# A change to a kernel

A Trainium2 kernel in raw Bass. Each change is traced through the code before it is run; then its result is given, and at the end why.

## The inputs

The reference program's inputs, by name, type and shape:

~~~text
L0_attn_x: float32 [2, 1024, 512]
L0_attn_log_decay: float32 [16]
L0_attn_Wq: float32 [512, 512]
L0_attn_Wk: float32 [512, 512]
L0_attn_Wv: float32 [512, 512]
L0_attn_Wo: float32 [512, 512]
L0_attn_Wg1: float32 [512, 32]
L0_attn_Wg2: float32 [32, 512]
L0_attn_norm_w: float32 [512]
L0_ffn_W1: float32 [2048, 512]
L0_ffn_W2: float32 [512, 2048]
L0_ffn_W3: float32 [2048, 512]
L1_attn_z: float32 [4, 512, 512]
L1_attn_W_bc: float32 [128, 512]
L1_attn_W_dt: float32 [512, 64]
L1_attn_b_dt: float32 [512]
L1_attn_A_log: float32 [512, 32]
L1_attn_D_param: float32 [512]
L1_ffn_w_gate_up: float32 [4096, 512]
L1_ffn_w_down: float32 [512, 2048]
~~~

## The kernel

This version passes the check below. Parts that the changes do not touch are left out, as marked.

~~~python
from contextlib import ExitStack
import concourse.bass as bass
from concourse import mybir
F32 = mybir.dt.float32
F32R = mybir.dt.float32r
BF16 = mybir.dt.bfloat16
I32 = mybir.dt.int32
ALU = mybir.AluOpType
ACT = mybir.ActivationFunctionType
P = 128
D = 512
KD = D // P
BATCH, SEQ = 2, 1024
TOK = BATCH * SEQ
TT = 512
NT = TOK // TT
TILES_PER_SEQ = SEQ // TT
HID = 2048
NH, HD = 16, 32
HPT = P // HD
CH = 128
CPT = TT // CH
NS = 32
RK = 64
EPS = 1e-5
# ... lines 26 to 31 stand in the diff
CW = C_EPS + 1
def bcast(ap, shape):
    return ap.to_broadcast(shape)
class Prog:
    def __init__(self, nc, ctx):
        self.nc, self.ctx = nc, ctx
    def sb(self, name, shape, dt=F32):
        return self.ctx.enter_context(self.nc.sbuf_tensor(name, shape, dt))
    def ps(self, name, shape, dt=F32):
        return self.ctx.enter_context(self.nc.psum_tensor(name, shape, dt))
    def sem(self, name):
        return self.nc.alloc_semaphore(name)
def three_passes(pe, out, w_hi, w_lo, x_hi, x_lo, first, last):
# ... lines 45 to 118 stand in the diff
        wg2 = p.sb("wg2", [HD, D])
        dmask = p.sb("decay_st", [P, HPT, KD, CH])
        qdec = p.sb("q_decay", [P, KD, CH])
        kdec = p.sb("k_decay", [P, D])
        cdec = p.sb("chunk_decay", [P, KD])
        xh = p.sb("attn_x_hi", [P, KD, TT], F32R)
        xl = p.sb("attn_x_lo", [P, KD, TT], F32R)
        qT = p.sb("qT", [P, KD, TT])
        kT = p.sb("kT", [P, KD, TT])
        v = p.sb("v", [P, CPT, D])
# ... lines 129 to 150 stand in the diff
        s_at, s_dt = p.sem("proj_taken_by_act"), p.sem("proj_taken_by_dve")
        s_g1p, s_g1 = p.sem("g1_product"), p.sem("g1_ready")
        s_qd = p.sem("qd_ready")
        s_sc, s_pr = p.sem("scores_done"), p.sem("probs_ready")
        s_o, s_og = p.sem("o_done"), p.sem("og_ready")
        s_u, s_um, s_us, s_st = (p.sem(n) for n in ("update_done", "update_masked", "state_scaled", "state_ready"))
# ... lines 157 to 165 stand in the diff
        class Round:
            def __init__(self, prev, items):
                self.prev, self.t, self.items = prev, prev + 1, items
                first = items is FIRST
                self.base = 0 if first else len(NEXT) * prev + len(FIRST)
                self.base_d = 0 if first else by_dve(NEXT) * prev + by_dve(FIRST)
                self.base_a = 0 if first else (len(NEXT) - by_dve(NEXT)) * prev + len(FIRST) - by_dve(FIRST)
            def at(self, name):
                return self.items.index(name)
            def done(self, name, m):
                return self.base + self.at(name) + m + 1
            def taken(self, i):
                n = by_dve(self.items[:i + 1])
                if by_dve(self.items[i:i + 1]):
                    return s_dt, self.base_d + n + CREDITS
                return s_at, self.base_a + i + 1 - n
            def out(self, name, m):
                return self.taken(self.at(name) + m)
        def rounds(eng, body):
            body(Round(-1, FIRST))
            with eng.Fori(0, NT - 1) as prev:
                body(Round(prev, NEXT))
            body(Round(NT - 1, TAIL))
# ... lines 189 to 203 stand in the diff
                        if i < 2:
                            pe.wait_ge(s_dt, rd.base_d + i - 1 + CREDITS)
                        else:
                            pe.wait_ge(*rd.taken(i - 2))
                        return proj[:, i % 2]
                    def project(name, w, m, hi, lo):
                        out = bank(rd.at(name) + m)
                        for k in range(KD):
                            mm = three_passes(pe, out, aw_hi[:, w, k, m * P:(m + 1) * P],
                                              aw_lo[:, w, k, m * P:(m + 1) * P],
                                              hi[:, k, :], lo[:, k, :], k == 0, k == KD - 1)
                        mm.then_inc(s_pj, 1)
                    def norms():
                        pe.wait_ge(s_sq, t)
                        for m in range(KD):
                            out = bank(rd.at("norm") + m)
                            pe.matmul(out, const[:, C_HEAD:C_HEAD + P], sq[:, m, :]).then_inc(s_pj, 1)
                    def outputs():
# ... lines 222 to 238 stand in the diff
                        for k in range(KD):
                            mm = three_passes(pe, out, xh[:, k, cs], xl[:, k, cs],
                                              aw_hi[:, 2, k, :], aw_lo[:, 2, k, :], k == 0, k == KD - 1)
# ... lines 242 to 247 stand in the diff
                    mm.then_inc(s_g1p, 1)
                    pe.wait_ge(s_g1, t + 1)
                    for m in range(KD):
                        out = bank(rd.at("gate") + m)
# ... lines 252 to 257 stand in the diff
                        for m in range(KD):
                            mm = pe.transpose(out[:, m * P:(m + 1) * P], kT[:, m, c * CH:(c + 1) * CH],
                                              const[:, C_ID:C_ID + P])
                        mm.then_inc(s_pj, 1)
                    for c in range(CPT):
                        n = CPT * t + c
                        cs = slice(c * CH, (c + 1) * CH)
                        for j in range(HPT):
                            r = slice(j * HD, (j + 1) * HD)
                            if not (items is FIRST and c == 0):
                                pe.wait_ge(s_pr, HPT * n)
                            for m in range(KD):
                                mm = pe.matmul(scores[:, j, m, :], kT[r, m, cs], qT[r, m, cs])
                            mm.then_inc(s_sc, 1)
# ... lines 272 to 278 left out
                        pe.wait_ge(*rd.out("kT", c))
                        if not (items is FIRST and c == 0):
                            pe.wait_ge(s_um, n)
                        for m in range(KD):
                            mm = pe.matmul(u_ps[:, m, :], kd[:, c, m * P:(m + 1) * P], v[:, c, m * P:(m + 1) * P])
                        mm.then_inc(s_u, 1)
                        for j in range(HPT):
                            pe.wait_ge(s_pr, HPT * n + j + 1)
                            for m in range(KD):
                                h = m * HPT + j
                                mm = pe.matmul(o_ps[j * HD:(j + 1) * HD, m, :], v[:, c, h * HD:(h + 1) * HD],
                                               pr[:, j, m, :], start=False, stop=True, skip_group_check=True,
                                               tile_position=(0, j * HD))
                        mm.then_inc(s_o, 1)
# ... lines 293 to 312 stand in the diff
                        for m in range(KD):
# ... lines 314 to 330 stand in the diff
                        act.copy(xh[:, :, :], x[:, :, bass.ts(t, TT)]).then_inc(s_xh, 1)
                    if items is not FIRST:
                        act.wait_ge(s_og, CPT * t)
                        act.activation(sq[:, :, :], og[:, :, :], ACT.Square).then_inc(s_sq, 1)
                    if items is TAIL:
# ... lines 336 to 359 stand in the diff
                dve.memset(st[:, :, :], 0.0).then_inc(s_zero, 1)
                dve.memset(live[:, :], -1).then_inc(s_zero, 1)
# ... lines 362 to 373 stand in the diff
                    if items is not FIRST:
                        dve.wait_ge(s_og, CPT * t)
                        for m in range(KD):
                            dve.wait_ge(s_sd, KD * rd.prev + m + 1)
                            dve.scalar_tensor_tensor(out=on[:, m, :], in0=og[:, m, :], scalar=nw[:, m:m + 1],
                                                     in1=sd[:, m % 2], op0=ALU.mult, op1=ALU.mult).then_inc(s_on, 1)
                        dve.wait_ge(s_oh, t)
                        dve.tensor_tensor(onl[:, :, :], on[:, :, :], onh[:, :, :].bitcast(F32),
                                          ALU.subtract).then_inc(s_ol, 1)
                        for m in range(KD):
                            dve.wait_ge(s_pj, rd.done("wo", m))
                            xt = x[:, m, bass.ts(rd.prev, TT)]
                            dve.tensor_tensor(xt, xt, proj[:, (rd.at("wo") + m) % 2], ALU.add).then_inc(s_dt, 1)
                    if items is TAIL:
                        return
                    dve.wait_ge(*rd.out("q", KD - 1))
# ... lines 390 to 393 left out
                    dve.wait_ge(s_st, (CPT + 1) * t)
# ... lines 395 to 398 left out
                    for c in range(CPT):
                        dve.wait_ge(s_pj, rd.done("kT", c))
                        dve.tensor_tensor(kd[:, c, :], proj[:, (rd.at("kT") + c) % 2], kdec[:, :], ALU.mult)\
                           .then_inc(s_dt, 1)
                    dve.wait_ge(s_st, (CPT + 1) * t + 1)
                    for c in range(CPT):
                        n = CPT * t + c
                        for j in range(HPT):
                            dve.wait_ge(s_sc, HPT * n + j + 1)
                            dve.tensor_tensor(pr[:, j], scores[:, j], dmask[:, j], ALU.mult).then_inc(s_pr, 1)
# ... lines 409 to 417 left out
                        dve.tensor_tensor(st[:, :, :], st[:, :, :], um[:, :, :], ALU.add).then_inc(s_st, 1)
                        dve.wait_ge(s_o, n + 1)
                        dve.wait_ge(*rd.out("gate", KD - 1))
                        dve.tensor_tensor(og[:, :, c * CH:(c + 1) * CH], o_ps[:, :, :],
                                          sig[:, :, c * CH:(c + 1) * CH], ALU.mult).then_inc(s_og, 1)
                        dve.wait_ge(s_st, n + t + 2)
                rounds(dve, body)
def ffn_phase(nc, const, tag, x, w13_d, w2_d, out=None):
    with ExitStack() as ctx:
# ... lines 427 to 433 left out
        w2h = p.sb(f"{tag}_w2_hi", [P, 2, HC, D], F32R)
# ... lines 435 to 440 left out
        sd = p.sb(f"{tag}_rstd", [P, TT])
        gate = p.ps(f"{tag}_gate", [P, TT])
# ... lines 443 to 446 left out
        s_r13, s_r2, s_wh, s_w13l, s_w2l = (p.sem(f"{tag}_{n}") for n in (
            "w13_in", "w2_in", "w_hi", "w13_lo", "w2_lo"))
        s_gu, s_s, s_h, s_hh, s_hl, s_y, s_add = (p.sem(f"{tag}_{n}") for n in (
            "gate_up_done", "silu_done", "h_done", "h_hi", "h_lo", "y_done", "y_added"))
        s_m, s_c, s_q, s_v, s_ln, s_r, s_x, s_xh, s_xl, s_o = (p.sem(f"{tag}_{n}") for n in (
# ... lines 452 to 456 left out
        with nc.Block() as block:
            @block.sync
            def _(sp):
                with sp.Fori(0, NG) as g:
                    sp.wait_ge(s_w13l, g)
                    sp.dma_start(raw13[:, :, :, :].rearrange("p a k n -> p (a k n)"), w13_d[:, g, :]).then_inc(s_r13, 16)
                    sp.wait_ge(s_w2l, g)
                    sp.dma_start(raw2[:, :, :].rearrange("p c d -> p (c d)"), w2_d[:, g, :]).then_inc(s_r2, 16)
                if out is not None:
                    for t in range(NT):
                        sp.wait_ge(s_x, AFTER + t + 1)
                        sp.dma_start(out[:, :, t * TT:(t + 1) * TT], x[:, :, t * TT:(t + 1) * TT]).then_inc(s_o, 16)
                    sp.wait_ge(s_o, 16 * NT)
            @block.gpsimd
            def _(pool):
                with pool.Fori(0, NG // 2) as gp:
                    for slot in range(2):
                        g = gp * 2 + slot
                        pool.wait_ge(s_wh, 2 * g + 1)
                        pool.tensor_tensor(w13l[:, slot], raw13[:, :, :, :], w13h[:, slot].bitcast(F32),
                                           ALU.subtract).then_inc(s_w13l, 1)
                        pool.wait_ge(s_wh, 2 * g + 2)
                        pool.tensor_tensor(w2l[:, slot], raw2[:, :, :], w2h[:, slot].bitcast(F32),
                                           ALU.subtract).then_inc(s_w2l, 1)
            @block.tensor
            def _(pe):
                def average(bank, src):
                    for k in range(KD):
                        mm = pe.matmul(bank[:, :], const[:, C_MEAN:C_MEAN + P], src(k),
# ... lines 486 to 498 left out
                def gate_up(g, t, c, slot):
                    q = (g * NT + t) * HC + c
                    pe.wait_ge(s_h, q + HC)
                    for a, bank in ((0, gate), (1, up)):
                        for k in range(KD):
                            cs = slice(c * P, (c + 1) * P)
                            mm = three_passes(pe, bank[:, :], w13h[:, slot, a, k, cs], w13l[:, slot, a, k, cs],
                                              xh[:, k, tok(t)], xl[:, k, tok(t)], k == 0, k == KD - 1)
                    mm.then_inc(s_gu, 1)
                def down(g, t, c, slot):
# ... lines 509 to 512 left out
                    for m in range(KD):
                        ms = slice(m * P, (m + 1) * P)
                        mm = three_passes(pe, y[:, m], w2h[:, slot, c, ms], w2l[:, slot, c, ms],
                                          hh[:, c], hl[:, c], c == 0, c == HC - 1)
                    mm.then_inc(s_y, 1)
# ... lines 518 to 570 left out
            def _(act):
# ... lines 572 to 643 left out
            def _(dve):
# ... lines 645 to 651 left out
                def scale(i, t):
# ... lines 653 to 667 left out
                def add(g, t):
# ... lines 669 to 711 left out
def scan_prepare_phase(nc, const, x, sel, feat, a, delta, du, parts, sel_d, wbc_d, wdt_d, fp_d):
    with ExitStack() as ctx:
# ... lines 714 to 731 left out
        with nc.Block() as block:
            @block.sync
            def _(sp):
                sp.dma_start(wbc[:, :, :, :], wbc_d).then_inc(s_in, 16)
                sp.dma_start(wdt[:, :], wdt_d).then_inc(s_in, 16)
                sp.dma_start(feat[:, :], fp_d[:, 0:2 * KD]).then_inc(s_in, 16)
                sp.dma_start(a[:, :, :], fp_d[:, 2 * KD:].rearrange("p (k n) -> p k n", k=KD)).then_inc(s_in, 16)
                sp.dma_start(sel[:, :, :], sel_d).then_inc(s_in, 16)
                sp.wait_ge(s_in, 80)
            @block.tensor
            def _(pe):
                pe.wait_ge(s_in, 80)
                def project(t, s, done):
                    pe.wait_ge(s_r, 2 * done)
                    pe.wait_ge(s_sp, 2 * done)
                    for i in range(2):
                        for k in range(KD):
                            mm = pe.matmul(bc[:, s, i], wbc[:, k, i, :], x[:, k, bass.ts(t, TT)],
                                           start=(k == 0), stop=(k == KD - 1))
                        mm.then_inc(s_bc, 1)
                def step_size(t, s, done):
                    pe.wait_ge(s_r, 2 * t + 2)
                    for m in range(KD):
                        pe.wait_ge(s_re, KD * done + (m + 1 if s else 0))
                        pe.matmul(dt[:, m], wdt[:, m * P:(m + 1) * P], rank[:, s]).then_inc(s_dt, 1)
                tiles(pe, [project, step_size])
            @block.scalar
            def _(act):
                act.wait_ge(s_in, 80)
                act.activation(a[:, :, :], a[:, :, :], ACT.Exp).then_inc(s_a, 1)
                act.wait_ge(s_a, 1)
                act.mul(a[:, :, :], a[:, :, :], -1.0).then_inc(s_a, 1)
                def ranks(t, s, done):
                    act.wait_ge(s_bc, 2 * t + 2)
                    act.wait_ge(s_dt, KD * done)
                    for i in range(2):
                        act.copy(rank[i * RH:(i + 1) * RH, s], bc[P - RH:P, s, i]).then_inc(s_r, 1)
                def magnitude(t, s, done):
                    act.wait_ge(s_de, done)
                    for m in range(KD):
                        act.wait_ge(s_dt, KD * t + m + 1)
                        act.activation(soft[:, s, m, :], dt[:, m], ACT.Abs, bias=bdt[:, m:m + 1]).then_inc(s_ab, 1)
                def exponent(t, s, done):
                    act.wait_ge(s_ab, KD * t + KD)
                    act.activation(soft[:, s], soft[:, s], ACT.Exp, scale=-1.0).then_inc(s_so, 1)
                def logarithm(t, s, done):
                    act.wait_ge(s_so, 2 * done + s + 1)
                    act.activation(soft[:, s], soft[:, s], ACT.Ln, bias=1.0).then_inc(s_so, 1)
                tiles(act, [ranks, magnitude, exponent, logarithm])
                act.wait_ge(s_a, 2)
            @block.vector
            def _(dve):
# ... lines 784 to 815 left out
            def _(pool):
                with pool.Fori(0, NT) as t:
                    pool.wait_ge(s_de, t + 1)
                    pool.tensor_tensor(du[:, :, bass.ts(t, TT)], delta[:, :, bass.ts(t, TT)],
                                       x[:, :, bass.ts(t, TT)], ALU.mult).then_inc(s_du, 1)
def scan_phase(nc, const, x, sel, feat, a, delta, du, parts):
    HF = KD // 2
    SEGS = TILES_PER_SEQ * 2
    Q = 4
    with ExitStack() as ctx:
# ... lines 826 to 839 left out
        s_b, s_c, s_bs, s_da, s_db, s_h, s_hl, s_hc, s_y, s_yt, s_yo, s_z, s_ga, s_gp = (p.sem(f"scan_{n}") for n in names)
# ... lines 841 to 859 left out
        with nc.Block() as block:
            @block.tensor
            def _(pe):
                def spread_b(st, u):
                    pe.wait_ge(s_bs, st.s - 2 + 1 + C_BS)
                    pe.matmul(b_ps[:, u % 2], sel[:, st.n, :], parts[:, 0, bass.ts(st.t, TT)]).then_inc(s_b, 1)
                def spread_c(st, u):
                    pe.wait_ge(s_hc, st.s - 2 + 1 + C_HC)
                    pe.matmul(c_ps[:, u % 2], sel[:, st.n, :], parts[:, 1, bass.ts(st.t, TT)]).then_inc(s_c, 1)
                def sum_states(s, u, start):
                    pe.wait_ge(s_hc, s + 1 + C_HC)
                    for f in range(HF):
                        mm = pe.matmul(y[:, f], const[:, C_ID:C_ID + P], hc[:, u % 2, f, :],
                                       start=start, stop=True, skip_group_check=True)
                    mm.then_inc(s_y, 1)
                def body(st, u):
                    if not (st.known and st.n == 0):
                        start = st.known and st.n == 1
                        if start:
                            pe.wait_ge(s_yo, HF * (SEGS * st.b + st.seg))
                        sum_states(st.s - 1, u - 1, start)
                    spread_c(st.after(1), u + 1)
                    spread_b(st.after(Q), u)
# ... lines 883 to 891 left out
            def _(act):
                def take_b(st, u):
                    act.wait_ge(s_b, st.s + 1)
                    act.wait_ge(s_db, st.s - Q + 1 + C_DB)
                    act.copy(bs[:, u % Q], b_ps[:, u % 2]).then_inc(s_bs, 1)
                def decays(st, f):
                    m = HF * st.half + f
                    act.wait_ge(s_h, HF * (st.s - 1) + f + 1 + C_H)
                    if st.known:
                        act.sem_inc(s_ga, 1)
                    act.activation(da[:, f], delta[:, m, bass.ts(st.t, TT)], ACT.Exp,
                                   scale=a[:, m, bass.ds(st.n, 1)]).then_inc(s_da, 1)
                def keep(s, u, half, n):
                    act.wait_ge(s_h, HF * s + HF + C_H)
                    act.copy(hlast[:, HF * half:HF * (half + 1), bass.ds(n, 1)],
                             hs[:, u % 2, :, TT - 1:TT]).then_inc(s_hl, 1)
                def body(st, u):
                    decays(st, 0)
                    take_b(st.after(2), u + 2)
                    decays(st, 1)
                    if not (st.known and st.n == 0):
                        keep(st.s - 1, u - 1, st.half, st.n - 1)
                zero = Step(0, 0, 0, True)
                for k in range(2):
                    take_b(zero.after(k), k)
                with act.Fori(0, BATCH) as b:
                    for seg in range(SEGS):
                        steps(act, b, seg, body)
                        keep(SEGS * NS * b + NS * (seg + 1) - 1, 1, seg % 2, NS - 1)
            @block.gpsimd
            def _(pool):
                pool.sem_inc(s_bs, C_BS)
                pool.sem_inc(s_db, C_DB)
                def body(st, u):
                    pool.wait_ge(s_bs, st.s + 1 + C_BS)
                    pool.wait_ge(s_h, HF * (st.s - Q + 1) + C_H)
                    pool.sem_inc(s_gp, 1)
                    pool.tensor_tensor(db[:, u], du[:, HF * st.half:HF * (st.half + 1), bass.ts(st.t, TT)],
                                       bs[:, u].unsqueeze(1).to_broadcast([P, HF, TT]),
                                       ALU.mult).then_inc(s_db, 1)
                with pool.Fori(0, BATCH) as b:
                    for seg in range(SEGS):
                        steps(pool, b, seg, body)
            @block.vector
            def _(dve):
                dve.sem_inc(s_hl, C_HL)
                dve.sem_inc(s_hc, C_HC)
                dve.sem_inc(s_h, C_H)
                def scan(st, u, f):
                    m = HF * st.half + f
                    dve.wait_ge(s_da, HF * st.s + f + 1)
                    dve.tensor_tensor_scan(hs[:, u % 2, f, :], da[:, f], db[:, u, f, :],
                                           hlast[:, m, bass.ds(st.n, 1)], ALU.mult, ALU.add).then_inc(s_h, 1)
# ... lines 945 to 950 left out
                def leave(b, seg):
                    done = SEGS * b + seg
                    dve.wait_ge(s_y, NS * (done + 1))
                    for f in range(HF):
                        m = HF * (seg % 2) + f
                        xt = x[:, m, bass.ts(TILES_PER_SEQ * b + seg // 2, TT)]
                        dve.wait_ge(s_yo, HF * done)
                        dve.scalar_tensor_tensor(out=tmp[:, f], in0=xt, scalar=dpar[:, m:m + 1], in1=y[:, f],
                                                 op0=ALU.mult, op1=ALU.add).then_inc(s_yt, 1)
                    for f in range(HF):
                        m = HF * (seg % 2) + f
                        xt = x[:, m, bass.ts(TILES_PER_SEQ * b + seg // 2, TT)]
                        dve.wait_ge(s_yt, HF * done + f + 1)
                        dve.tensor_tensor(xt, xt, tmp[:, f], ALU.add).then_inc(s_yo, 1)
                def body(st, u):
                    dve.wait_ge(s_db, st.s + 1 + C_DB)
                    dve.wait_ge(s_hl, st.s - 1 + C_HL)
                    dve.wait_ge(s_hc, st.s - 1 + C_HC)
                    scan(st, u, 0)
                    if not (st.known and st.n == 0):
                        if not (st.known and st.n == 1 and st.seg == 0):
                            dve.wait_ge(s_y, st.s - 2)
                        else:
                            dve.wait_ge(s_y, SEGS * NS * st.b)
                        times_c(st.s - 1, u - 1)
                    scan(st, u, 1)
                    if st.known and st.n == 1 and st.seg > 0:
                        leave(st.b, st.seg - 1)
                with dve.Fori(0, BATCH) as b:
                    dve.wait_ge(s_hl, SEGS * NS * b + C_HL)
                    dve.memset(hlast[:, :, :], 0.0).then_inc(s_z, 1)
                    dve.wait_ge(s_z, b + 1)
                    for seg in range(SEGS):
                        if seg >= 2:
                            dve.wait_ge(s_hl, SEGS * NS * b + NS * (seg - 1) + C_HL)
                        steps(dve, b, seg, body)
                        last = SEGS * NS * b + NS * (seg + 1) - 1
                        dve.wait_ge(s_y, last - 1)
                        times_c(last, 1)
                    leave(b, SEGS - 1)
# ... lines 991 to 1007 stand in the diff
            sel = q.sb("selectors", [3 * NS, NS, P], BF16)
            feat = q.sb("scan_feat", [P, 2 * KD])
            a = q.sb("a_neg", [P, KD, NS])
            delta, du = q.sb("delta", [P, KD, TOK]), q.sb("delta_x", [P, KD, TOK])
            bc_parts = q.sb("bc_parts", [3 * NS, 2, TOK + TT], BF16)
            scan_prepare_phase(nc, const, x, sel, feat, a, delta, du, bc_parts, sel_d, wbc_d, wdt_d, fp_d)
            scan_phase(nc, const, x, sel, feat, a, delta, du, bc_parts)
        ffn_phase(nc, const, "ffn1", x, w13b, w2b, out)
def kernel(**inputs):
    import ml_dtypes
    import numpy as np
    import concourse.bacc as bacc
    from concourse.bass_utils import run_bass_kernel_spmd
    def rows(w):
        return np.ascontiguousarray(w.reshape(w.shape[0] // P, P, w.shape[1]).transpose(1, 0, 2))
# ... lines 1023 to 1028 left out
    const = np.zeros((P, CW), f)
# ... lines 1030 to 1032 left out
    had = np.ones((1, 1))
    while len(had) < P:
        had = np.block([[had, had], [had, -had]])
# ... lines 1036 to 1038 left out
    const[:, C_POS:C_POS + P] = i[None] + 1
    const[:, C_BD:C_BD + P] = i[:, None] // HD == i[None] // HD
    const[:, C_REV] = CH - 1 - i
    const[:, C_M1] = -(i >= NS).astype(f)
    const[:, C_M2] = -(i >= 2 * NS).astype(f)
    const[:, C_EPS] = EPS
    sel = np.zeros((3 * NS, NS, P), ml_dtypes.bfloat16)
    for s in range(NS):
        sel[s::NS, s] = 1
    ld = n["L0_attn_log_decay"]
    wbc = n["L1_attn_W_bc"].T
    wb, wc = wbc[:, RK:RK + NS], wbc[:, RK + NS:]
# ... lines 1051 to 1057 stand in the diff
        "ld_cols": np.ascontiguousarray(np.broadcast_to(np.repeat(ld, HD), (P, D))),
        "wg1": rows(n["L0_attn_Wg1"]),
        "wg2": np.ascontiguousarray(n["L0_attn_Wg2"]),
        "norm_w": np.ascontiguousarray(n["L0_attn_norm_w"].reshape(KD, P).T),
        "w13a": grouped(n["L0_ffn_W1"].T, n["L0_ffn_W3"].T),
        "selectors": sel,
        "wbc": rows(np.concatenate([wb, wb, wb, wbc[:, :RK // 2], wc, wc, wc, wbc[:, RK // 2:RK]], axis=1))
        .reshape(P, KD, 2, P),
        "wdt": np.ascontiguousarray(n["L1_attn_W_dt"].T),
        "scan_feat": np.concatenate([n["L1_attn_b_dt"].reshape(KD, P).T, n["L1_attn_D_param"].reshape(KD, P).T,
                                     rows(n["L1_attn_A_log"]).reshape(P, KD * NS)], axis=1),
        "w13b": grouped(n["L1_ffn_w_gate_up"][:HID].T, n["L1_ffn_w_gate_up"][HID:].T),
# ... lines 1070 to 1079 left out
~~~

## The check

Each version is built for the chip and then run in the instruction-level simulator with its race detector on. The run must end, and the outputs must be finite and agree with the reference within bounds. A version can fail by a data race, a semaphore race, a deadlock, NaN or inf, wrong values, a read of memory that it has not written, or a refusal by the build. The simulator fills memory that was never written with NaN and refuses most reads of bytes that still belong to an earlier tile.

## Change 1, to the kernel above

~~~diff
--- before.py
+++ after.py
@@ -26,6 +26,9 @@
 GW = 256
 NG = HID // GW
 HC = GW // P
+NC = HID // P
+SW = 64
+NSL = D // SW
 C_ID, C_MEAN, C_HEAD, C_HAD, C_DIFF, C_MASK, C_POS, C_BD = (i * P for i in range(8))
 C_REV = 8 * P
 C_M1, C_M2, C_EPS = C_REV + 1, C_REV + 2, C_REV + 3
@@ -45,74 +48,12 @@
     pe.matmul(out, w_hi, x_hi, start=first, stop=False)
     pe.matmul(out, w_hi, x_lo, start=False, stop=False)
     return pe.matmul(out, w_lo, x_hi, start=False, stop=last)
-def hadamard_phase(nc, const, w2n, aw_hi, aw_lo, w2h, cn, aw, x_dram, x, s_x):
-    NC = HID // P
-    STAGES = NC.bit_length() - 1
+def attention_phase(nc, const, x, cn, x_dram, aw_d, ld_tok, ld_feat, ld_cols, wg1_d, wg2_d, nw_d, w2n, w2h):
     with ExitStack() as ctx:
         p = Prog(nc, ctx)
-        a = p.sb("had_a", [P, NC, D])
-        b = p.sb("had_b", [P, NC, D])
-        aw_raw = p.sb("attn_w_raw", [P, 1, KD, D])
-        acc = p.ps("had_acc", [P, 4, D])
-        bufs = [a, b]
-        s_const, s_w2, s_aw = p.sem("const_in"), p.sem("w2_in"), p.sem("attn_w_in")
-        s_stage = p.sem("had_stage_done")
-        s_mm = p.sem("had_product_done")
-        s_ev = p.sem("had_scaled")
-        s_hi, s_lo = p.sem("attn_w_hi"), p.sem("attn_w_lo")
-        s_out = p.sem("w2h_stored")
-        last = bufs[STAGES % 2]
-        other = bufs[(STAGES + 1) % 2]
-        with nc.Block() as block:
-            @block.sync
-            def _(sp):
-                sp.dma_start(a[:, :, :], w2n).then_inc(s_w2, 16)
-                sp.dma_start(const[:, :], cn).then_inc(s_const, 16)
-                for t in range(NT):
-                    sp.dma_start(x[:, :, t * TT:(t + 1) * TT], x_dram[:, :, t * TT:(t + 1) * TT]).then_inc(s_x[t], 16)
-                for i in range(4):
-                    sp.wait_ge(s_lo, i)
-                    sp.dma_start(aw_raw[:, 0], aw[i]).then_inc(s_aw, 16)
-                for c in range(0, NC, 4):
-                    sp.wait_ge(s_ev, c + 4)
-                    sp.dma_start(w2h[:, c:c + 4, :], other[:, c:c + 4, :]).then_inc(s_out, 16)
-                sp.wait_ge(s_out, 16 * (NC // 4))
-            @block.vector
-            def _(dve):
-                dve.wait_ge(s_w2, 16)
-                for s in range(STAGES):
-                    h = 1 << s
-                    src = bufs[s % 2][:, :, :].rearrange("p (g two h) d -> p g two (h d)", two=2, h=h)
-                    dst = bufs[(s + 1) % 2][:, :, :].rearrange("p (g two h) d -> p g two (h d)", two=2, h=h)
-                    if s:
-                        dve.wait_ge(s_stage, 2 * s)
-                    dve.tensor_tensor(dst[:, :, 0], src[:, :, 0], src[:, :, 1], ALU.add).then_inc(s_stage, 1)
-                    dve.tensor_tensor(dst[:, :, 1], src[:, :, 0], src[:, :, 1], ALU.subtract).then_inc(s_stage, 1)
-            @block.tensor
-            def _(pe):
-                pe.wait_ge(s_stage, 2 * STAGES)
-                pe.wait_ge(s_const, 16)
-                for c in range(NC):
-                    if c >= 4:
-                        pe.wait_ge(s_ev, c - 3)
-                    pe.matmul(acc[:, c % 4], const[:, C_HAD:C_HAD + P], last[:, c, :]).then_inc(s_mm, 1)
-            @block.scalar
-            def _(act):
-                for i in range(4):
-                    act.wait_ge(s_aw, 16 * (i + 1))
-                    act.copy(aw_hi[:, i], aw_raw[:, 0]).then_inc(s_hi, 1)
-                for c in range(NC):
-                    act.wait_ge(s_mm, c + 1)
-                    act.mul(other[:, c, :], acc[:, c % 4], float(HID) ** -0.5).then_inc(s_ev, 1)
-            @block.gpsimd
-            def _(pool):
-                for i in range(4):
-                    pool.wait_ge(s_hi, i + 1)
-                    pool.tensor_tensor(aw_lo[:, i], aw_raw[:, 0], aw_hi[:, i].bitcast(F32), ALU.subtract)\
-                        .then_inc(s_lo, 1)
-def attention_phase(nc, const, x, s_x, aw_hi, aw_lo, ld_tok, ld_feat, ld_cols, wg1_d, wg2_d, nw_d):
-    with ExitStack() as ctx:
-        p = Prog(nc, ctx)
+        aw_hi = p.sb("attn_w_hi", [P, 4, KD, D], F32R)
+        aw_lo = p.sb("attn_w_lo", [P, 4, KD, D], F32R)
+        had = [p.sb("had_a", [P, NC, SW]), p.sb("had_b", [P, NC, SW])]
         small = p.sb("attn_small", [P, NH + KD + KD + 1])
         ldt, ldf, nw = small[:, 0:NH], small[:, NH:NH + KD], small[:, NH + KD:NH + 2 * KD]
         wg1 = p.sb("wg1", [P, KD, HD])
@@ -129,22 +70,25 @@
         kd = p.sb("k_decayed", [P, CPT, D])
         qd = p.sb("q_decayed", [P, KD, TT])
         live = p.sb("state_live", [P, NT], I32)
-        sig = p.sb("gate_sigmoid", [P, KD, TT])
+        sig = p.sb("gate_sigmoid_or_og", [P, KD, TT])
         pr = p.sb("probs", [P, HPT, KD, CH])
-        og = p.sb("o_gated", [P, KD, TT])
         g1 = p.sb("g1", [HD, TT])
         st = p.sb("state", [P, KD, CH])
         um = p.sb("state_update", [P, KD, CH])
         sd = p.sb("head_rstd", [P, 2, TT])
         sq = pr[:, :, :, :].rearrange("p a b c -> p a (b c)")
-        on = og
+        on = og = sig
+        raws = [kd[:, :, :], pr[:, :, :, :].rearrange("p a b c -> p a (b c)")]
         onh, onl = xh, xl
         scores = p.ps("scores", [P, HPT, KD, CH])
         o_ps = p.ps("o_ps", [P, KD, CH])
         u_ps = p.ps("u_ps", [P, KD, CH])
         proj = p.ps("proj", [P, 2, TT])
         g1_ps = o_ps[0:HD, :, :].rearrange("p m c -> p (m c)")
-        s_sm = p.sem("attn_small_in")
+        s_sm, s_const, s_aw = p.sem("attn_small_in"), p.sem("const_in"), [p.sem(f"attn_w{i}_in") for i in range(4)]
+        s_x = [p.sem(f"x_in{t}") for t in range(NT)]
+        s_wh, s_wl = p.sem("attn_w_hi_ready"), p.sem("attn_w_lo_ready")
+        s_w2, s_bf, s_had, s_w2h = (p.sem(n) for n in ("w2_in", "butterflies", "w2_transformed", "w2h_stored"))
         s_dexp, s_dm = p.sem("decay_exp"), p.sem("decay_masked")
         s_xh, s_xl = p.sem("attn_xh"), p.sem("attn_xl")
         s_pj = p.sem("proj_done")
@@ -157,9 +101,14 @@
         s_sq, s_sd, s_on = (p.sem(n) for n in ("squares", "head_rstd_ready", "on_ready"))
         s_zero, s_go = p.sem("attn_cleared"), p.sem("attn_go_pool")
         s_oh, s_ol = p.sem("on_hi"), p.sem("on_lo")
-        FIRST = ["q"] * KD + ["k"] * KD + ["v"] * CPT + ["gate"] * KD + ["kT"] * CPT
-        NEXT = ["q"] * KD + ["norm"] * KD + ["k"] * KD + ["v"] * CPT + ["gate"] * KD + ["wo"] * KD + ["kT"] * CPT
+        FIRST = (["q"] * KD + ["k"] * KD + ["had0"] * 2 + ["v"] * CPT + ["gate"] * KD + ["had1"] * 2
+                 + ["kT"] * CPT)
+        NEXT = (["q"] * KD + ["norm"] * KD + ["k"] * KD + ["had0"] * 2 + ["v"] * CPT + ["gate"] * KD
+                + ["wo"] * KD + ["had1"] * 2 + ["kT"] * CPT)
         TAIL = ["norm"] * KD + ["wo"] * KD
+        STAGES = NC.bit_length() - 1
+        BF = 2 * STAGES
+        assert STAGES % 2 == 0 and NSL == 2 * NT
         def by_dve(items):
             return sum(n in ("kT", "wo") for n in items)
         CREDITS = 2
@@ -189,15 +138,43 @@
         with nc.Block() as block:
             @block.sync
             def _(sp):
+                def load_x(t):
+                    sp.dma_start(x[:, :, t * TT:(t + 1) * TT], x_dram[:, :, t * TT:(t + 1) * TT]).then_inc(s_x[t], 16)
+                def load_w(i):
+                    if i >= 2:
+                        sp.wait_ge(s_wl, i - 1)
+                    sp.dma_start(raws[i % 2], aw_d[i]).then_inc(s_aw[i], 16)
+                load_w(0)
+                load_x(0)
+                load_w(1)
                 sp.dma_start(ldt, ld_tok).then_inc(s_sm, 16)
                 sp.dma_start(ldf, ld_feat).then_inc(s_sm, 16)
                 sp.dma_start(nw, nw_d).then_inc(s_sm, 16)
                 sp.dma_start(kdec[:, :], ld_cols).then_inc(s_sm, 16)
                 sp.dma_start(wg1[:, :, :], wg1_d).then_inc(s_sm, 16)
                 sp.dma_start(wg2[:, :], wg2_d).then_inc(s_sm, 16)
+                sp.dma_start(const[:, :], cn).then_inc(s_const, 16)
+                load_w(2)
+                load_w(3)
+                def body(rd):
+                    if rd.items is TAIL:
+                        return
+                    for i in range(2):
+                        j = 2 * rd.t + i
+                        if i:
+                            sp.wait_ge(s_pj, rd.done("had0", 1))
+                        elif rd.items is NEXT:
+                            sp.wait_ge(s_pj, rd.base - CPT)
+                        sp.dma_start(had[0][:, :, :].rearrange("p c d -> p (c d)"), w2n[:, j, :]).then_inc(s_w2, 16)
+                        sp.wait_ge(s_had, 2 * j + 2)
+                        sp.dma_start(w2h[:, :, bass.ts(j, SW)], had[1][:, :, :]).then_inc(s_w2h, 16)
+                    if rd.items is FIRST:
+                        for t in range(1, NT):
+                            load_x(t)
+                rounds(sp, body)
+                sp.wait_ge(s_w2h, 16 * NSL)
             @block.tensor
             def _(pe):
-                pe.wait_ge(s_sm, 96)
                 def body(rd):
                     t, items = rd.t, rd.items
                     def bank(i):
@@ -222,17 +199,33 @@
                         pe.wait_ge(s_ol, t)
                         for m in range(KD):
                             project("wo", 3, m, onh, onl)
+                    def transform(i):
+                        pe.wait_ge(s_bf, BF * (2 * t + i) + BF)
+                        for half in range(2):
+                            out = bank(rd.at(f"had{i}") + half)
+                            for c in range(NC // 2):
+                                mm = pe.matmul(out[:, c * SW:(c + 1) * SW], const[:, C_HAD:C_HAD + P],
+                                               had[0][:, half * (NC // 2) + c, :])
+                            mm.then_inc(s_pj, 1)
                     if items is TAIL:
                         norms()
                         outputs()
                         return
+                    if items is FIRST:
+                        pe.wait_ge(s_wl, 1)
                     pe.wait_ge(s_xl, t + 1)
                     for m in range(KD):
                         project("q", 0, m, xh, xl)
                     if items is NEXT:
                         norms()
+                    if items is FIRST:
+                        pe.wait_ge(s_wl, 2)
                     for m in range(KD):
                         project("k", 1, m, xh, xl)
+                    if items is FIRST:
+                        pe.wait_ge(s_const, 16)
+                        pe.wait_ge(s_wl, 3)
+                    transform(0)
                     for c in range(CPT):
                         out = bank(rd.at("v") + c)
                         cs = slice(c * CH, (c + 1) * CH)
@@ -242,6 +235,8 @@
                         mm.then_inc(s_pj, 1)
                     if items is NEXT:
                         pe.wait_ge(s_og, CPT * t)
+                    else:
+                        pe.wait_ge(s_sm, 96)
                     for k in range(KD):
                         mm = pe.matmul(g1_ps, wg1[:, k, :], x[:, k, bass.ts(t, TT)],
                                        start=(k == 0), stop=(k == KD - 1))
@@ -252,6 +247,7 @@
                         pe.matmul(out, wg2[:, m * P:(m + 1) * P], g1[:, :]).then_inc(s_pj, 1)
                     if items is NEXT:
                         outputs()
+                    transform(1)
                     pe.wait_ge(*rd.out("v", CPT - 1))
                     for c in range(CPT):
                         out = bank(rd.at("kT") + c)
@@ -293,20 +289,23 @@
                 rounds(pe, body)
             @block.scalar
             def _(act):
-                act.wait_ge(s_sm, 96)
-                for j in range(HPT):
+                def weight_high(i):
+                    act.wait_ge(s_aw[i], 16)
+                    act.copy(aw_hi[:, i], raws[i % 2]).then_inc(s_wh, 1)
+                def decays():
+                    act.wait_ge(s_sm, 96)
+                    act.wait_ge(s_const, 16)
+                    for j in range(HPT):
+                        for m in range(KD):
+                            h = m * HPT + j
+                            act.activation(dmask[:, j, m, :], const[:, C_DIFF:C_DIFF + P], ACT.Exp,
+                                           scale=ldt[:, h:h + 1]).then_inc(s_dexp, 1)
                     for m in range(KD):
-                        h = m * HPT + j
-                        act.activation(dmask[:, j, m, :], const[:, C_DIFF:C_DIFF + P], ACT.Exp,
-                                       scale=ldt[:, h:h + 1]).then_inc(s_dexp, 1)
-                for m in range(KD):
-                    act.activation(qdec[:, m, :], const[:, C_POS:C_POS + P], ACT.Exp,
-                                   scale=ldf[:, m:m + 1]).then_inc(s_dexp, 1)
-                act.activation(kdec[:, :], kdec[:, :], ACT.Exp,
-                               scale=const[:, C_REV:C_REV + 1]).then_inc(s_dexp, 1)
-                act.activation(cdec[:, :], ldf, ACT.Exp, scale=float(CH)).then_inc(s_dexp, 1)
-                for t in range(NT):
-                    act.wait_ge(s_x[t], 16)
+                        act.activation(qdec[:, m, :], const[:, C_POS:C_POS + P], ACT.Exp,
+                                       scale=ldf[:, m:m + 1]).then_inc(s_dexp, 1)
+                    act.activation(kdec[:, :], kdec[:, :], ACT.Exp,
+                                   scale=const[:, C_REV:C_REV + 1]).then_inc(s_dexp, 1)
+                    act.activation(cdec[:, :], ldf, ACT.Exp, scale=float(CH)).then_inc(s_dexp, 1)
                 def body(rd):
                     t, items = rd.t, rd.items
                     def take(name, out, f):
@@ -314,17 +313,30 @@
                             act.wait_ge(s_pj, rd.done(name, m))
                             act.activation(out[:, m, :], proj[:, (rd.at(name) + m) % 2], f).then_inc(s_at, 1)
                     def head_rstd():
-                        for m in range(KD):
-                            act.wait_ge(s_pj, rd.done("norm", m))
-                            act.wait_ge(s_on, KD * rd.prev + max(m - 1, 0))
-                            act.activation(sd[:, m % 2], proj[:, (rd.at("norm") + m) % 2], ACT.Ln,
-                                           bias=const[:, C_EPS:C_EPS + 1]).then_inc(s_at, 1)
-                            act.wait_ge(*rd.out("norm", m))
-                            act.activation(sd[:, m % 2], sd[:, m % 2], ACT.Exp, scale=-0.5).then_inc(s_sd, 1)
+                        for pair in range(0, KD, 2):
+                            for m in range(pair, pair + 2):
+                                act.wait_ge(s_pj, rd.done("norm", m))
+                                act.wait_ge(s_on, KD * rd.prev + max(m - 1, 0))
+                                act.activation(sd[:, m % 2], proj[:, (rd.at("norm") + m) % 2], ACT.Ln,
+                                               bias=const[:, C_EPS:C_EPS + 1]).then_inc(s_at, 1)
+                            for m in range(pair, pair + 2):
+                                act.wait_ge(*rd.out("norm", m))
+                                act.activation(sd[:, m % 2], sd[:, m % 2], ACT.Exp, scale=-0.5).then_inc(s_sd, 1)
                     def high_of_normed():
                         act.wait_ge(s_on, KD * t)
                         act.wait_ge(s_pj, rd.base if items is TAIL else rd.done("v", CPT - 1))
                         act.copy(onh[:, :, :], on[:, :, :]).then_inc(s_oh, 1)
+                    def take_transformed(i):
+                        for half in range(2):
+                            act.wait_ge(s_pj, rd.done(f"had{i}", half))
+                            act.mul(had[1][:, half * (NC // 2):(half + 1) * (NC // 2), :],
+                                    proj[:, (rd.at(f"had{i}") + half) % 2].rearrange("p (c d) -> p c d", c=NC // 2),
+                                    float(HID) ** -0.5).then_inc(s_at, 1)
+                            act.wait_ge(*rd.out(f"had{i}", half))
+                            act.sem_inc(s_had, 1)
+                    if items is FIRST:
+                        weight_high(0)
+                        act.wait_ge(s_x[0], 16)
                     if items is not TAIL:
                         if items is NEXT:
                             act.wait_ge(s_pj, rd.base - CPT)
@@ -336,24 +348,51 @@
                         head_rstd()
                         high_of_normed()
                         return
+                    if items is FIRST:
+                        weight_high(1)
                     take("q", qT, ACT.Silu)
+                    if items is FIRST:
+                        weight_high(2)
                     if items is NEXT:
                         head_rstd()
                     take("k", kT, ACT.Silu)
+                    if items is FIRST:
+                        weight_high(3)
+                    take_transformed(0)
                     take("v", v, ACT.Silu)
                     if items is NEXT:
                         high_of_normed()
                     act.wait_ge(s_g1p, t + 1)
                     act.copy(g1[:, :], g1_ps).then_inc(s_g1, 1)
+                    if items is NEXT:
+                        act.wait_ge(s_ol, t)
                     take("gate", sig, ACT.Sigmoid)
+                    if items is FIRST:
+                        decays()
+                        for i in range(1, NT):
+                            act.wait_ge(s_x[i], 16)
+                    take_transformed(1)
                 rounds(act, body)
             @block.gpsimd
             def _(pool):
+                def butterflies(j):
+                    pool.wait_ge(s_w2, 16 * j + 16)
+                    pool.wait_ge(s_w2h, 16 * j)
+                    for s in range(STAGES):
+                        h = 1 << s
+                        src = had[s % 2][:, :, :].rearrange("p (g two h) d -> p g two (h d)", two=2, h=h)
+                        dst = had[(s + 1) % 2][:, :, :].rearrange("p (g two h) d -> p g two (h d)", two=2, h=h)
+                        if s:
+                            pool.wait_ge(s_bf, BF * j + 2 * s)
+                        pool.tensor_tensor(dst[:, :, 0], src[:, :, 0], src[:, :, 1], ALU.add).then_inc(s_bf, 1)
+                        pool.tensor_tensor(dst[:, :, 1], src[:, :, 0], src[:, :, 1], ALU.subtract).then_inc(s_bf, 1)
                 with pool.Fori(0, NT) as t:
                     pool.wait_ge(s_xh, t + 1)
                     pool.sem_inc(s_go, 1)
                     pool.tensor_tensor(xl[:, :, :], x[:, :, bass.ts(t, TT)], xh[:, :, :].bitcast(F32),
                                        ALU.subtract).then_inc(s_xl, 1)
+                    butterflies(2 * t)
+                    butterflies(2 * t + 1)
             @block.vector
             def _(dve):
                 dve.sem_inc(s_dt, CREDITS)
@@ -362,12 +401,16 @@
                 dve.wait_ge(s_zero, 2)
                 for b in range(BATCH):
                     dve.memset(live[:, b * TILES_PER_SEQ:b * TILES_PER_SEQ + 1], 0).then_inc(s_zero, 1)
+                for i in range(4):
+                    dve.wait_ge(s_wh, i + 1)
+                    dve.tensor_tensor(aw_lo[:, i], raws[i % 2], aw_hi[:, i].bitcast(F32), ALU.subtract).then_inc(s_wl, 1)
                 dve.wait_ge(s_dexp, HPT * KD + KD + 2)
                 dve.tensor_tensor(dmask[:, :, :, :].rearrange("p a b c -> p (a b) c"),
                                   dmask[:, :, :, :].rearrange("p a b c -> p (a b) c"),
                                   const[:, C_MASK:C_MASK + P].unsqueeze(1).to_broadcast([P, NH, CH]),
                                   ALU.mult).then_inc(s_dm, 1)
                 dve.wait_ge(s_dm, 1)
+                dve.wait_ge(s_wl, 4)
                 dve.wait_ge(s_zero, 2 + BATCH)
                 def body(rd):
                     t, items = rd.t, rd.items
@@ -991,17 +1034,11 @@
 def program(nc, x_d, cn, w2n, aw, ld_tok, ld_feat, ld_cols, wg1_d, wg2_d, nw_d, w13a, sel_d, wbc_d, wdt_d,
             fp_d, w13b, w2b, out):
     w2h = nc.dram_tensor("w2_hadamard", (P, HID // P, D), F32, kind="Internal").ap()
-    s_x = [nc.alloc_semaphore(f"x_in{t}") for t in range(NT)]
     with ExitStack() as ctx:
         p = Prog(nc, ctx)
         const = p.sb("const", [P, CW])
         x = p.sb("x", [P, KD, TOK])
-        with ExitStack() as attn:
-            q = Prog(nc, attn)
-            aw_hi = q.sb("attn_w_hi_sb", [P, 4, KD, D], F32R)
-            aw_lo = q.sb("attn_w_lo_sb", [P, 4, KD, D], F32R)
-            hadamard_phase(nc, const, w2n, aw_hi, aw_lo, w2h, cn, aw, x_d, x, s_x)
-            attention_phase(nc, const, x, s_x, aw_hi, aw_lo, ld_tok, ld_feat, ld_cols, wg1_d, wg2_d, nw_d)
+        attention_phase(nc, const, x, cn, x_d, aw, ld_tok, ld_feat, ld_cols, wg1_d, wg2_d, nw_d, w2n, w2h)
         ffn_phase(nc, const, "ffn0", x, w13a, w2h.rearrange("p (g c) d -> p g (c d)", g=NG))
         with ExitStack() as scan:
             q = Prog(nc, scan)
@@ -1051,7 +1088,8 @@
     arrays = {
         "x_t": rows(n["L0_attn_x"].reshape(TOK, D).T),
         "const": const,
-        "w2a_t": rows(n["L0_ffn_W2"].T),
+        "w2a_t": np.ascontiguousarray(rows(n["L0_ffn_W2"].T).reshape(P, NC, NSL, SW).transpose(0, 2, 1, 3))
+        .reshape(P, NSL, NC * SW),
         "attn_w": np.stack([rows(n[f"L0_attn_{w}"]) for w in ("Wq", "Wk", "Wv", "Wo")]),
         "ld_tok": np.ascontiguousarray(np.broadcast_to(ld, (P, NH))),
         "ld_feat": np.ascontiguousarray(np.repeat(ld, HD).reshape(KD, P).T),
~~~

### Trace

1. Hunks in order.
- Constants: `NC` = 16, `SW` = 64, `NSL` = 8.
- `hadamard_phase` is removed. Its loads of const, x and the attention weights, the split into `aw_hi`/`aw_lo`, the butterflies and the w2h stores move into `attention_phase`, with `had` as two [P, 16, 64] tiles.
- Tiles: `og` loses its own tile and becomes `sig`. `raws` views `kd` and `pr`. New semaphores are `s_const`, `s_aw[4]`, `s_x[4]`, `s_wh`, `s_wl`, `s_w2`, `s_bf`, `s_had`, `s_w2h`.
- Item lists: `had0` and `had1`, two items each, enter FIRST and NEXT.
- SP: `load_x`, `load_w`, and a `rounds` body that loads and stores slabs.
- PE: `transform(i)`, plus waits on `s_wl`, `s_const`, `s_sm`.
- ACT: `weight_high`, `decays`, paired `head_rstd`, `take_transformed`, waits on `s_x[1..3]`.
- Pool: `butterflies`. DVE: four `aw_lo` subtractions.
- `program`: one call; `w2a_t` is laid out as [P, 8, 1024].

2. Space. `og` was 4·512·4 = 8192 bytes per partition. Each `had` tile is 16·64·4 = 4096, so two take 8192. The weight tiles keep their shape and the 64 KiB of the old phase buffers is gone. Growth in this phase is zero.

3. Do the item counts still pair the banks? FIRST = 4+4+2+4+4+2+4 = 24, NEXT = 4·4+2+4+4+2+4 = 32, both even, so `i % 2` keeps parity across rounds. NEXT with prev 0 has base 24; TAIL has 24+3·32 = 120. ACT takes q, (norm), k, had0, v, gate, had1, the order of the non-DVE items, so `s_at` counts agree. PE issues q, (norm), k, had0, v, gate, (wo), had1, kT, the order of the lists, which suits `s_pj`.

4. `transform`: eight matmuls of 64 columns fill 512 fp32, one bank. Each defaults to starting a group, and the PSUM page of the Trainium skill says that this clears bits of the bank, not data; nothing accumulates over the disjoint columns. Legal.

5. Slab buffers. `STAGES` = 4, so stage 3 goes from `had[1]` to `had[0]`, and PE reads `had[0]`. ACT writes `had[1]` after `s_pj`, which follows `s_bf` 8, so stage 3's reads are over. `butterflies(1)` first waits `s_w2h` ≥ 16, so store 0 is finished before stage 0 rewrites `had[1]`. Load 1 into `had[0]` follows `sp.wait_ge(s_pj, rd.done("had0", 1))`. In-phase stages wait `s_bf` 8j+2s. One store and one load are in flight at a time on their semaphores: ordered.

6. Weights. `load_w(2)` waits `s_wl` ≥ 1, which DVE gives after `s_wh` 1; both readers of `raws[0]` are then done. `load_w(3)` waits `s_wl` ≥ 2. Each load has its own `s_aw[i]`. DVE's later writes of `kd` and `pr` follow `dve.wait_ge(s_wl, 4)`. PE waits `s_wl` 1, 2, 3 before q, k, v. ACT's `weight_high(1)` precedes `take("q")`, and `weight_high(2)` follows it; q needs only `s_wl` 1, so that start moves.

7. Does the first round progress on every queue? SP: `load_w(0)`, `load_x(0)`, `load_w(1)`, small loads, const, `load_w(2)`, `load_w(3)`, then body FIRST, t = 0. ACT: `weight_high(0)`, `s_x[0]`, copy to `xh`, `weight_high(1)`, q, `weight_high(2)`, k, `weight_high(3)`, `take_transformed(0)`. Pool makes `xl`, then `butterflies(0)` after load 0. PE does `transform(0)` at `s_bf` 8. ACT raises `s_had` to 2.

8. SP with i = 0, j = 0: `sp.wait_ge(s_had, 2 * j + 2)` is 2, met; store 0 is issued. With i = 1, j = 1: `s_pj` done for had0 is met, load 1 is issued, and `sp.wait_ge(s_had, 2 * j + 2)` now wants 4. The only increments of `s_had` are `act.sem_inc(s_had, 1)` in `take_transformed`, two per call, so value 4 needs `take_transformed(1)` of the first round.

9. What does ACT do before that call? After v, g1 and gate, under `if items is FIRST:` it runs `decays()` (`s_sm` 96 and `s_const` 16, both issued long before) and then `for i in range(1, NT): act.wait_ge(s_x[i], 16)`. Only afterwards comes `take_transformed(1)`.

10. Who raises `s_x[1]`? Only `load_x(1)`. The calls are `load_x(0)` at the start and, in the SP body, `if rd.items is FIRST: for t in range(1, NT): load_x(t)`. That `if` is at the indentation of `for i in range(2):`, so it runs after both slabs, i.e. after the wait for `s_had` ≥ 4 in step 8. SP waits for `s_had` 4 from ACT; ACT waits for `s_x[1]` ≥ 16 from SP. The cycle has no other source, and SP's queue issues in order past no unmet wait.

11. Could the semaphores escape it? `s_had` receives no credit, and `s_x` is now allocated locally and named nowhere else in the printed code; the elided attention lines are existing DVE and PE work and belong to neither queue. Pool completes `butterflies(1)`, PE completes `transform(1)` into two banks, then stops in `bank` for kT 0, which needs had1 half 0 taken. DVE passes its mask, since `decays()` did run, and stops before kd for lack of kT. Every engine is parked.

12. Remaining places, briefly. `og` as `sig`: DVE writes in place per chunk, and NEXT's gate take waits `s_ol`, after `onh` and `onl` have been made from it. `head_rstd` by pairs: m = 2 waits for `s_on` 1, which DVE gives after `s_sd` 1 from the first pair; m = 3 waits for `s_on` 2, fine. These lie in code that is never reached.

13. Weighing. No build refusal or unordered access shows in the first round before the stop. The circular wait between SP's `s_had` 4 and ACT's `s_x[1]` is fixed by program order on both queues, so it is met on every schedule, in round one. The forecast is a deadlock.

Verdict before the run: it deadlocks (chance of passing: 3 in 100).

### Result

The version deadlocked.

~~~text
DeadlockException: Deadlock detected!
simulate(): machine quiescent with 44 timeline(s) still parked — deadlock:
  core 0 I-1399: parked on SemWait { wait: SyncWait { sync_type: semaphore, id: 107, ant_name: Some("x_in1"), wait_mode: sem_ge_imm, wait_value: Some(16), wait_reg: None }, receive_overhead_ns: 4 }
  core 0 I-1616: parked on SemWait { wait: SyncWait { sync_type: semaphore, id: 118, ant_name: Some("attn_xh"), wait_mode: sem_ge_reg, wait_value: None, wait_reg: Some("Pool_tmp_1613") }, receive_overhead_ns: 8 }
  core 0 I-1706: parked on SemWait { wait: SyncWait { sync_type: semaphore, id: 120, ant_name: Some("proj_done"), wait_mode: sem_ge_imm, wait_value: Some(21), wait_reg: None }, receive_overhead_ns: 7 }
  core 0 I-345: parked on SemWait { wait: SyncWait { sync_type: semaphore, id: 121, ant_name: Some("proj_taken_by_act"), wait_mode: sem_ge_imm, wait_value: Some(19), wait_reg: None }, receive_overhead_ns: 29 }
[cut]
~~~

## Trying a fix

Step 10 found this fault. Parked I-1399 on "x_in1" at 16 is ACT's wait on `s_x[1]`; "proj_done" 21 and "proj_taken_by_act" 19 are `kT` 0 and its bank behind it. `load_x(1)` must not follow the `s_had` 4 wait.

~~~diff
--- before.py
+++ after.py
@@ -160,4 +160,7 @@
                     if rd.items is TAIL:
                         return
+                    if rd.items is FIRST:
+                        for t in range(1, NT):
+                            load_x(t)
                     for i in range(2):
                         j = 2 * rd.t + i
@@ -169,7 +172,4 @@
                         sp.wait_ge(s_had, 2 * j + 2)
                         sp.dma_start(w2h[:, :, bass.ts(j, SW)], had[1][:, :, :]).then_inc(s_w2h, 16)
-                    if rd.items is FIRST:
-                        for t in range(1, NT):
-                            load_x(t)
                 rounds(sp, body)
                 sp.wait_ge(s_w2h, 16 * NSL)
~~~

The three remaining x loads need no wait, so issuing them before the slab loop lets ACT pass `s_x[1..3]` and reach `take_transformed(1)`, which gives `s_had` 4. Each load has its own semaphore and its own columns of `x`, unread until ACT's wait. No count or space changes. The risk is a second fault in the NEXT rounds, never reached before; the `sig` aliasing, slab reuse and paired `head_rstd` recount cleanly, so a pass is likely. Chance of passing: 88 in 100.

The patched version passed the check.

The pass confirms the cycle and shows no second fault in the later rounds; the patched version was not run on a chip. The patch cures the fault, adding no wait and keeping the phases merged. It gives up the order in which SP issues both slab loads of the first round ahead of `load_x(1)` to `load_x(3)`. Putting ACT's waits on `s_x[1]` to `s_x[3]` after `take_transformed(1)` would break the same cycle from the other side (not run).

## Why change 1 failed

The rule, from the code and the one instruction stream per engine that the Trainium skill's "Trainium Architecture — The Big Picture" states, is that SP cannot pass an unmet wait, so a load behind a wait must not be what the wait's producer needs first. In the earlier kernel `hadamard_phase` issued all x loads before any SP wait. A chip would hang too (not run).

The trace in hindsight. The forecast was right. Step 10 decided it, with steps 8 and 9 supplying the two ends of the cycle. Step 11's stops of PE and DVE agree with the message.

Step 2 is false where it says "64 KiB of the old phase buffers is gone": `had_a` and `had_b` took 32 KiB each and `attn_w_raw` 8 KiB, so 72 KiB went. The conclusion on space stands.

Step 11 assigned the left-out attention lines to DVE and PE by inference; nothing in the cycle needs them. The patched version's pass bears out steps 5 and 12 for the simulator only, as the failing run never reached the later rounds.

To carry over. When loads move from an earlier phase into a queue that also waits for a consumer, check for each load that no wait ahead of it on that queue needs an increment the consumer makes only after that load.
